# Moving the key-bias term of the attention scores from a broadcast matmul into the projection matmul and the first transpose group

A Trainium2 kernel in raw Bass, reviewed for correctness before it was run.

## The reference

~~~python
import numpy as np
import jax
import jax.numpy as jnp
def _softmax(x, axis=-1):
    return jax.nn.softmax(x, axis=axis)
def _gelu(x):
    return jax.nn.gelu(x, approximate=True)
def _silu(x):
    return jax.nn.silu(x)
def _sigmoid(x):
    return jax.nn.sigmoid(x)
def _layernorm(x, axis=-1, eps=1e-05):
    m = jnp.mean(x, axis=axis, keepdims=True)
    v = jnp.var(x, axis=axis, keepdims=True)
    return (x - m) / jnp.sqrt(v + eps)
def _scatter_add(tgt, idx, src, axis=0):
    return tgt.at[idx].add(src)
def _segment_sum(src, seg, n):
    return jax.ops.segment_sum(src, seg, n)
kernel_name = 'mk_xattn_ffn_d1_seqx_r8_71bc03'
def setup_inputs(seed: int=0):
    np.random.seed(seed)
    _w = jnp.asarray
    def _rec_inputs():
        import jax
        import jax.numpy as jnp
        _rk = jax.random.key(seed)
        x = -0.0003929 + 0.9999 * jax.random.normal(jax.random.fold_in(_rk, 1), (16, 128, 128), jnp.float32)
        _lenS = 128 - jax.random.randint(jax.random.fold_in(_rk, 7), (16,), 0, max(1, 128 // 4) + 1, jnp.int32)
        _lenS2 = 128 - jax.random.randint(jax.random.fold_in(_rk, 8), (16,), 0, max(1, 128 // 4) + 1, jnp.int32)
        _ctx_1024P = jax.random.normal(jax.random.fold_in(_rk, 11), (16, 16, 128), jnp.float32)
        _ctx_1024c = jax.random.dirichlet(jax.random.fold_in(_rk, 511), 0.3 * jnp.ones((16,), jnp.float32), (16, 128))
        _ctx_1024t = jnp.einsum('bsk,bkd->bsd', _ctx_1024c, _ctx_1024P)
        _ctx_1024t = _ctx_1024t * jax.lax.rsqrt(jnp.mean(jnp.square(_ctx_1024t)) + 1e-12) * 0.953939
        ctx_1024 = 2.81802e-05 + 1.00001 * (_ctx_1024t + 0.3 * jax.random.normal(jax.random.fold_in(_rk, 611), (16, 128, 128), jnp.float32))
        return (x, ctx_1024)
    x, ctx_1024 = _rec_inputs()
    def _L0_xattn_setup():
        import jax, jax.numpy as jnp
        import numpy as np
        D_MODEL = 128
        H = 16
        HEAD_DIM = D_MODEL // H
        D_K = 64
        D_V = 64
        key = jax.random.key(seed)
        ks = jax.random.split(key, 11)
        B, L = (4, 512)
        s_in = 1.0 / np.sqrt(HEAD_DIM)
        s_out = 1.0 / np.sqrt(H * D_V)
        return {'Q': jax.random.normal(ks[0], (B, L, D_MODEL), jnp.float32), 'K': jax.random.normal(ks[1], (B, L, D_MODEL), jnp.float32), 'V': jax.random.normal(ks[2], (B, L, D_MODEL), jnp.float32), 'Wq': jax.random.normal(ks[3], (HEAD_DIM, D_K), jnp.float32) * s_in, 'bq': jnp.zeros((D_K,), jnp.float32), 'Wk': jax.random.normal(ks[4], (HEAD_DIM, D_K), jnp.float32) * s_in, 'bk': jnp.zeros((D_K,), jnp.float32), 'Wv': jax.random.normal(ks[5], (HEAD_DIM, D_V), jnp.float32) * s_in, 'bv': jnp.zeros((D_V,), jnp.float32), 'Wo': jax.random.normal(ks[6], (H * D_V, D_MODEL), jnp.float32) * s_out, 'bo': jnp.zeros((D_MODEL,), jnp.float32)}
    _L0_xattn_all = _L0_xattn_setup()
    _L0_xattn_in = {k: v for k, v in _L0_xattn_all.items() if k in ('Wq', 'bq', 'Wk', 'bk', 'Wv', 'bv', 'Wo', 'bo')}
    del _L0_xattn_all
    def _L0_ffn_setup():
        import jax, jax.numpy as jnp
        import numpy as np
        E = 8
        K = 2
        D = 128
        F = 512
        def _selected_matmul(inp, weight, scales, one_hot):
            wq = weight * scales
            all_out = jnp.einsum('mk,bkn->bmn', inp, wq)
            return jnp.einsum('bm,bmn->mn', one_hot, all_out)
        key = jax.random.key(seed)
        ks = jax.random.split(key, 8)
        inputs = jax.random.normal(ks[0], (1, 256, D), dtype=jnp.float32)
        router_w = jax.random.normal(ks[1], (D, E), dtype=jnp.float32) * 0.02
        wv = jax.random.normal(ks[2], (E, D, F), dtype=jnp.float32) * 0.02
        sv = jax.random.uniform(ks[3], (E, 1, F), dtype=jnp.float32, minval=0.5, maxval=1.5)
        w = jax.random.normal(ks[4], (E, D, F), dtype=jnp.float32) * 0.02
        s = jax.random.uniform(ks[5], (E, 1, F), dtype=jnp.float32, minval=0.5, maxval=1.5)
        w1 = jax.random.normal(ks[6], (E, F, D), dtype=jnp.float32) * 0.02
        s1 = jax.random.uniform(ks[7], (E, 1, D), dtype=jnp.float32, minval=0.5, maxval=1.5)
        return {'inputs': inputs, 'router_w': router_w, 'wv': wv, 'sv': sv, 'w': w, 's': s, 'w1': w1, 's1': s1}
    _L0_ffn_all = _L0_ffn_setup()
    _L0_ffn_in = {k: v for k, v in _L0_ffn_all.items() if k in ('router_w', 'wv', 'sv', 'w', 's', 'w1', 's1')}
    del _L0_ffn_all
    return {'x': x, 'ctx_1024': ctx_1024, 'L0_xattn_Wq': _L0_xattn_in['Wq'], 'L0_xattn_bq': _L0_xattn_in['bq'], 'L0_xattn_Wk': _L0_xattn_in['Wk'], 'L0_xattn_bk': _L0_xattn_in['bk'], 'L0_xattn_Wv': _L0_xattn_in['Wv'], 'L0_xattn_bv': _L0_xattn_in['bv'], 'L0_xattn_Wo': _L0_xattn_in['Wo'], 'L0_xattn_bo': _L0_xattn_in['bo'], 'L0_ffn_router_w': _L0_ffn_in['router_w'], 'L0_ffn_wv': _L0_ffn_in['wv'], 'L0_ffn_sv': _L0_ffn_in['sv'], 'L0_ffn_w': _L0_ffn_in['w'], 'L0_ffn_s': _L0_ffn_in['s'], 'L0_ffn_w1': _L0_ffn_in['w1'], 'L0_ffn_s1': _L0_ffn_in['s1']}
def reference(x, ctx_1024, L0_xattn_Wq, L0_xattn_bq, L0_xattn_Wk, L0_xattn_bk, L0_xattn_Wv, L0_xattn_bv, L0_xattn_Wo, L0_xattn_bo, L0_ffn_router_w, L0_ffn_wv, L0_ffn_sv, L0_ffn_w, L0_ffn_s, L0_ffn_w1, L0_ffn_s1):
    import jax
    import jax.numpy as jnp
    def _L0_xattn_ref(Q, K, V, Wq, bq, Wk, bk, Wv, bv, Wo, bo):
        import jax, jax.numpy as jnp
        import numpy as np
        D_MODEL = 128
        H = 16
        HEAD_DIM = D_MODEL // H
        D_K = 64
        D_V = 64
        B, L, D = Q.shape
        Qr = Q.reshape(B, L, H, HEAD_DIM)
        Kr = K.reshape(B, L, H, HEAD_DIM)
        Vr = V.reshape(B, L, H, HEAD_DIM)
        Q_ = Qr @ Wq + bq
        K_ = Kr @ Wk + bk
        V_ = Vr @ Wv + bv
        scores = jnp.einsum('blhk,blgk->blhg', Q_, K_) / jnp.sqrt(jnp.float32(D_K))
        attn = jax.nn.softmax(scores, axis=-1)
        x = jnp.einsum('blhg,blgv->blhv', attn, V_)
        x = x.reshape(B, L, H * D_V)
        return x @ Wo + bo
    def _L0_ffn_ref(inputs, router_w, wv, sv, w, s, w1, s1):
        import jax, jax.numpy as jnp
        import numpy as np
        E = 8
        K = 2
        D = 128
        F = 512
        def _selected_matmul(inp, weight, scales, one_hot):
            wq = weight * scales
            all_out = jnp.einsum('mk,bkn->bmn', inp, wq)
            return jnp.einsum('bm,bmn->mn', one_hot, all_out)
        B, S, Dm = inputs.shape
        x = inputs.reshape(B * S, Dm)
        logits = jnp.dot(x.astype(jnp.float32), router_w)
        probs = jax.nn.softmax(logits, axis=-1)
        expert_gate, expert_index = jax.lax.top_k(probs, K)
        xb = jnp.repeat(x, K, axis=0)
        one_hot = jax.nn.one_hot(expert_index.reshape(-1), E, axis=0)
        v = _selected_matmul(xb, wv, sv, one_hot)
        y = jax.nn.gelu(_selected_matmul(xb, w, s, one_hot))
        out = _selected_matmul(v * y, w1, s1, one_hot)
        out = out.reshape(B, S, K, Dm)
        out = jnp.sum(expert_gate.reshape(B, S, K, 1) * out, axis=2)
        return out
    x = x + _L0_xattn_ref(_layernorm(x, axis=-1), ctx_1024, ctx_1024, L0_xattn_Wq, L0_xattn_bq, L0_xattn_Wk, L0_xattn_bk, L0_xattn_Wv, L0_xattn_bv, L0_xattn_Wo, L0_xattn_bo)
    x = x + _L0_ffn_ref(_layernorm(x, axis=-1), L0_ffn_router_w, L0_ffn_wv, L0_ffn_sv, L0_ffn_w, L0_ffn_s, L0_ffn_w1, L0_ffn_s1)
    return x
_drawn_inputs = setup_inputs
def setup_inputs(seed=0):
    import zlib
    import numpy as np
    out = dict(_drawn_inputs(seed))
    spreads = {'L0_xattn_bq': (0.0, 0.1),
     'L0_xattn_bk': (0.0, 0.1),
     'L0_xattn_bv': (0.0, 0.1),
     'L0_xattn_bo': (0.0, 0.1)}
    factors = {}
    for name, (base, spread) in spreads.items():
        noise = np.random.default_rng([zlib.crc32(name.encode()), seed]).standard_normal(out[name].shape)
        drawn = base * np.exp(spread * noise) if base else spread * noise
        out[name] = jnp.asarray(drawn.astype(out[name].dtype))
    for name, factor in factors.items():
        out[name] = (out[name] * factor).astype(out[name].dtype)
    return out
~~~

## The kernel before

This version passed the check below.

Parts that the change does not touch are left out, as marked.

~~~python
import math
from contextlib import ExitStack
import concourse.bass as bass
from concourse import mybir
ALU = mybir.AluOpType
ACT = mybir.ActivationFunctionType
AX_X = mybir.AxisListType.X
F32 = mybir.dt.float32
I32 = mybir.dt.int32
U32 = mybir.dt.uint32
P = 128
NT = 16
G = 4
NG = NT // G
H = 16
HD = 8
DK = 64
E = 8
F = 512
FC = F // P
TOP = 2
ROWW = P + 2
TOKENS = NT * P
REGION = TOKENS + P
TILES = (TOP * TOKENS + E * (P - 1)) // P
SPARE = TOP * G
assert SPARE >= TILES - TOP * TOKENS // P
EARLY_G = NG // 2
EARLY = -(-(TOP * TOKENS * EARLY_G // NG - E * (P - 1)) // P)
MID_G = NG - 1
MID = -(-(TOP * TOKENS * MID_G // NG - E * (P - 1)) // P)
MIDDLE = MID - EARLY
LEFT = TILES - MID
DONE = (NT - 4, NT - 2, NT)
LEVELS = len(DONE)
COVER = [(TOP * TOKENS * t // NT + E * (P - 1)) // P for t in DONE[:-1]]
KEPT = 3
SENT = TILES - KEPT
OWNERS = 27
LAST = NT - DONE[-2]
assert COVER[-1] <= SENT and LAST * TOP == G
assert REGION % P == 0
ROWS = E * REGION + SPARE * P
NOWHERE = 1 << 20
XB = 18
EPS = 1e-5
SCALE = DK ** -0.5
def xattn_moe_kernel(nc, x, ctx, Wq, bq, Wk, bk, Wv, bv, Wo, bo, router_w, wv, sv, w, s, w1, s1, out):
    stack = ExitStack()
    with stack:
        def sb(name, shape, dt=F32):
            return stack.enter_context(nc.sbuf_tensor(name, shape, dt))
        def sem(name):
            return stack.enter_context(nc.semaphore(name))
        bank = [stack.enter_context(nc.psum_tensor(f"bank{i}", [P, 512], F32)) for i in range(8)]
# ... lines 56 to 68 left out
        routed = nc.dram_tensor("routed", [ROWS, ROWW], F32, kind="Internal").ap()
        expert_out = nc.dram_tensor("expert_out", [TOP * TOKENS, P], F32, kind="Internal").ap()
        ident = sb("ident", [P, P])
        ones = sb("ones", [P, P])
        before = sb("before", [P, P])
# ... lines 74 to 84 left out
        v9 = sb("v9", [HD + 1, 2 * DK])
        qT = sb("qT", [DK, HD + 1])
        kT = sb("kT", [DK, HD + 1])
        vT = sb("vT", [P, HD + 1])
        qT_rep = sb("qT_rep", [DK, H, HD])
        bq_rep = sb("bq_rep", [DK, P])
        wv2 = sb("wv2", [P, 2 * HD + 1])
        wo_sb = sb("wo_sb", [P, HD, P])
        out_bias = sb("out_bias", [HD + 1, P])
        bias_col = sb("bias_col", [P, 1])
        o_projT = sb("o_projT", [P, P])
        out_biasT = sb("out_biasT", [P, HD])
        q_proj = sb("q_proj", [P, HD + 1, H])
        wq_sum = sb("wq_sum", [DK, 1])
        o_proj = sb("o_proj", [P, P])
        router = sb("router", [P, E])
        x_sb = sb("x_sb", [P, NT, P])
        ctx_sb = sb("ctx_sb", [P, NT, P])
        ctx_ig = sb("ctx_ig", [P, NT, HD, H])
        stats = sb("stats", [P, NT, 6])
        mv = sb("mv", [P, NT, 2])
        rstd = sb("rstd", [P, NT])
        shift = sb("shift", [P, NT])
        vtmp = sb("vtmp", [P, NT])
        xn = sb("xn", [P, 2, P])
        xnT = sb("xnT", [P, G, P])
        qk = sb("qk", [P, 2, HD, H * H])
        neg_max = sb("neg_max", [P, 2, H])
        scoresT = sb("scoresT", [P, 2, P])
        shifted = sb("shifted", [P, 2, H, H])
        probs = sb("probs", [P, 2, H, H])
        rowsum = sb("rowsum", [P, 2, H])
        rowinv = sb("rowinv", [P, 2, H])
        pv = sb("pv", [P, 2, H, H, HD])
        zT = sb("zT", [P, 2, P])
        mv2 = sb("mv2", [P, NT, 2])
        vtmp2 = sb("vtmp2", [P, G])
        centre2 = sb("centre2", [P, G])
        root_p = sb("root_p", [P, G])
        sum2 = sb("sum2", [P, NT])
        squares = sb("squares", [P, 2, P])
        rstd2 = sb("rstd2", [P, G])
        shift2 = sb("shift2", [P, G])
        rows_of = [sb(f"rows{b}", [P, G, TOP, ROWW]) for b in range(3)]
        dest = sb("dest", [P, NT, TOP])
        gates_of = [sb(f"gates{b}", [P, G, TOP]) for b in range(3)]
        xn2 = sb("xn2", [P, G, P])
        xn2T = sb("xn2T", [P, G, P])
        top8 = sb("top8", [P, G, E])
        order = sb("order", [P, G, E], U32)
        r2 = sb("r2", [P, G, E + TOP])
        r3 = sb("r3", [P, G, E + TOP])
        pick = sb("pick", [P, TOP, G, E])
        picked_of = [sb(f"picked{b}", [P, E, G + 1]) for b in range(2)]
        runs = sb("runs", [P, E, G + 1])
# ... lines 140 to 181 left out
        v_tile = sb("v_tile", [P, 2, F])
        yo = sb("yo", [P, XB, P])
        token_rows = sb("token_rows", [P, LAST * P + 1])
        kept_dest = sb("kept_dest", [P, KEPT])
        not_before = after_attention(LAST * P + 1)
        whose = ctx_sb[:, 0:KEPT * LAST, :].rearrange("p (n m) d -> p n (m d)", n=KEPT)
        sv_rows = sb("sv_rows", [E * FC, P])
        sv_col = sb("sv_col", [P, E * FC])
        s1_sb = wo_sb[:, :, :].rearrange("p c n -> p (c n)")
        act_sb = sb("act_sb", [P, 2, F])
        hid = sb("hid", [P, 2, F])
        xs_i = xs[:, :, :].bitcast(I32)
        got = [pv[:, g // 2, (g % 2) * HD:(g % 2 + 1) * HD, :, :].rearrange("p g h i -> p (g h i)")
               for g in range(NG)]
        fin = qk[:, :, :, :].rearrange("p a (q i) s -> p (a q) (i s)", q=2)
        ld_small, ld_wo, ld_bo, ld_router, ld_sv = (sem(n) for n in (
            "ld_small", "ld_wo", "ld_bo", "ld_router", "ld_sv"))
        ld_x = [sem(f"ld_x{g}") for g in range(NG)]
        ld_ctx = [sem(f"ld_ctx{g}") for g in range(NG)]
        ld_wv, ld_wg, ld_gs, ld_w1, ld_s1 = (sem(n) for n in ("ld_wv", "ld_wg", "ld_gs", "ld_w1", "ld_s1"))
        pool_set = sem("pool_set")
        setup_pe, setup_dve, setup_step = sem("setup_pe"), sem("setup_dve"), sem("setup_step")
        ln1_mv, ln1_rstd, ln1_shift = sem("ln1_mv"), sem("ln1_rstd"), sem("ln1_shift")
        ln1_eps, ln1_centre = sem("ln1_eps"), sem("ln1_centre")
        ln1_stats = sem("ln1_stats")
        ctx_turned = sem("ctx_turned")
        xn_ready, xnT_psum, xnT_ready = sem("xn_ready"), sem("xnT_psum"), sem("xnT_ready")
        q_psum, qk_ready = sem("q_psum"), sem("qk_ready")
        sT_psum, sT_ready = sem("sT_psum"), sem("sT_ready")
        s_psum, max_ready, s_shifted = sem("s_psum"), sem("max_ready"), sem("s_shifted")
        p_ready, sum_ready, inv_ready, p_normed = (sem(n) for n in ("p_ready", "sum_ready", "inv_ready", "p_normed"))
        pv_pool, pv_dve = sem("pv_pool"), sem("pv_dve")
        zT_psum, zT_ready, o_psum, x2_ready = (sem(n) for n in ("zT_psum", "zT_ready", "o_psum", "x2_ready"))
        sv_ready, bias_psum = sem("sv_ready"), sem("bias_psum")
        w1_scaled = sem("w1_scaled")
        mean2_ready = sem("mean2_ready")
        mv2_ready, eps2_ready, rstd2_ready, centre2_ready, shift2_ready = (
            sem(n) for n in ("mv2_ready", "eps2_ready", "rstd2_ready", "centre2_ready", "shift2_ready"))
        xn2_ready, carry_ready, meta_ready = sem("xn2_ready"), sem("carry_ready"), sem("meta_ready")
        rows_ready, xn2T_psum, xn2T_ready, logits_psum = (
            sem(n) for n in ("rows_ready", "xn2T_psum", "xn2T_ready", "logits_psum"))
        logits_shifted, logits_exp, picked_ready, gates_ready, rank_psum, pos_ready = (
            sem(n) for n in ("logits_shifted", "logits_exp", "picked_ready", "gates_ready", "rank_psum", "pos_ready"))
        route_step = sem("route_step")
        scattered = [[sem(f"scattered{g}_{b}") for b in range(2)] for g in range(NG)]
        counts_psum, counts_read, table_step, early_ready, mid_ready, table_ready, spared = (
            sem(n) for n in ("counts_psum", "counts_read", "table_step", "early_ready", "mid_ready", "table_ready", "spared"))
        pool_table, left_ready = sem("pool_table"), sem("left_ready")
        prefilled = [sem(f"prefilled{g}") for g in range(NG)]
        xs_loaded = [sem(f"xs_loaded{b}") for b in range(XB)]
        y_sent = [sem(f"y_sent{b}") for b in range(XB)]
        xsT_psum, xsT_ready, gate_psum, val_psum = (
            sem(n) for n in ("xsT_psum", "xsT_ready", "gate_psum", "val_psum"))
        g_tile_ready, v_tile_ready = sem("g_tile_ready"), sem("v_tile_ready")
        act_ready, hid_ready, y_psum, yo_ready = (sem(n) for n in ("act_ready", "hid_ready", "y_psum", "yo_ready"))
        CHUNKS = [(0, 4), (4, 4), (8, 4), (12, 2), (14, 2)]
        AFTER = (0, 0, 0, 1, 2)
# ... lines 239 to 243 left out
        POOL_SET, EPS_SET = 17, 8
        SHARES = {3: 4, 6: 8, 7: 6, 10: 8, 11: 6}
        assert sum(SHARES.values()) == E * FC
        AHEAD = 2
        POOL_KEYS = 11
        NORM, LOGITS, PLACES = 6, 7, 8
        EARLY_TABLE = EARLY_G * G + 3
        POOL_TILES = NT - 2
        def sends(n):
            return {9: 2, 10: 3, 11: 5, 12: G * TOP} if n < EARLY_G - 1 else {9: 2, 11: G * TOP}
        def tile_at(g, j, lag):
            t = g * G + (AHEAD + j - lag)
            if isinstance(t, int) and not 0 <= t < NT:
                return None
            return t, (AHEAD + j - lag) % 2
        def quarter_of(j, lag):
            return (AHEAD + j - lag) % G
        def q_bank(b):
            return bank[1 + 4 * b]
        def group_at(g, j, lag):
# ... lines 264 to 273 left out
        def second_on(t):
            return not isinstance(t, int) or t >= 2
        def first_on(t):
            return not isinstance(t, int) or t >= 1
        STEADY = range(-G, NT - AHEAD)
        def got_of(t0, many):
            return got[t0 // G][:, t0 % G * TOP * P:(t0 % G + many) * TOP * P].rearrange("p (t n) -> p t n", t=many)
        def values(eng, t, b, g0, g1):
            many = g1 - g0
            keys = ctx_sb[:, t, :].rearrange("p (g i) -> p g i", g=H)
            return eng.tensor_tensor(pv[:, b, g0:g1, :, :],
                                     probs[:, b, :, g0:g1].rearrange("p h g -> p g h").unsqueeze(3).to_broadcast([P, many, H, HD]),
                                     keys[:, g0:g1, :].unsqueeze(2).to_broadcast([P, many, H, HD]), ALU.mult)
        def landed(eng, n):
            for half in scattered[n]:
# ... lines 289 to 332 left out
        SMALL = ((q9[0:HD, :], Wq), (k9[0:HD, :], Wk), (q9[HD:HD + 1, :], bq.unsqueeze(0)),
# ... lines 334 to 336 left out
        with nc.Block() as block:
            @block.sync
            def _(sp):
# ... lines 340 to 364 left out
                for n in range(NG):
                    rows = blocks[:, n * G * P:(n + 1) * G * P, :].rearrange("e (p r) w -> p e (r w)", p=P)
                    sp.dma_start(rows, pad_rows[:, :, :].rearrange("p r w -> p (r w)").unsqueeze(1).to_broadcast([P, E, G * ROWW])).then_inc(
                        prefilled[n], 16)
                kept_rows = expert_out[TOP * P * DONE[-2]:, :].rearrange("(p r) d -> p r d", p=P)
# ... lines 370 to 407 left out
            def _(pool):
# ... lines 409 to 444 left out
                for g in range(NG):
                    if g == 1:
                        for n in range(SPARE):
                            spare_tile(n)
                        pool.iota(token_rows[:, :], pattern=[[TOP, LAST * P + 1]], base=DONE[-2] * P * TOP, channel_multiplier=0,
                                  allow_small_or_imprecise_dtypes=True).then_inc(tokens_set, 1)
                    at = slice(g * G, g * G + G)
                    pool.wait_ge(ln1_mv, g * G + G)
# ... lines 453 to 523 left out
                for t in STEADY:
                    step(t // G, t % G)
                left_table(False)
                scatters(NG - 2, 0, 2)
                second_rstd(NG - 1, 0, G - 1, NG)
                scatters(NG - 2, 2, 4)
                second_rstd(NG - 1, G - 1, G, NG + 1)
                scatters(NG - 2, 4, 6)
                left_table(True)
                scatters(NG - 2, 6, G * TOP)
                scatters(NG - 1, 0, G * TOP)
# ... lines 535 to 548 left out
                for t in range(SENT):
# ... lines 550 to 552 left out
                    pool.indirect_dma_start(
                        out=expert_out[:, :],
                        out_offset=bass.IndirectOffsetOnAxis(ap=xs_i[:, t % XB, P:P + 1], axis=0),
                        in_=yo[:, t % XB, :], in_offset=None,
                        bounds_check=last_dest, oob_is_err=False).then_inc(y_sent[t % XB], 16)
                    if 0 <= t - OWNERS < KEPT:
                        owners(t - OWNERS)
            @block.scalar
            def _(act):
# ... lines 562 to 567 left out
                act.dma_start(wo_sb[:, :, :], Wo.rearrange("(c p) n -> p c n", p=P)).then_inc(ld_wo, 16)
                act.dma_start(out_bias[HD:HD + 1, :], bo.unsqueeze(0)).then_inc(ld_bo, 16)
                act.dma_start(sv_rows[:, :], sv.rearrange("e a (c p) -> (e a c) p", p=P)).then_inc(ld_sv, 16)
                act.dma_start(router[:, :], router_w).then_inc(ld_router, 16)
                def turn(g):
                    at = slice(g * G, g * G + G)
                    act.wait_ge(ld_ctx[g], 16)
                    nc.scalar.copy(ctx_ig[:, at, :, :],
                                   ctx_sb[:, at, :].rearrange("p t (h i) -> p t i h", h=H)).then_inc(ctx_turned, 1)
                def load_gelu():
                    nc.scalar.activation(pause_act[:, :], eps[:, 0:1], ACT.Gelu_apprx_tanh)
                def step(g, j):
                    if a := tile_at(g, j, 1):
                        exponentials(a[0])
                    if a := tile_at(g, j, 3):
                        residual(a[0])
                        second_mean(a[0])
                        second_squares(a[0])
                    if a := group_at(g, j, LOGITS):
                        normed(a[0], G // 2)
                    if a := tile_at(g, j, 0):
                        t, b = a
                        act.wait_ge(sT_psum, t + 1)
                        if first_on(t):
                            act.wait_ge(s_psum, t)
                        nc.scalar.copy(scoresT[:, :, :].rearrange("p c t -> p (c t)"),
                                       bank[2][:, 0:2 * P]).then_inc(sT_ready, 1)
                    for n, turns in enumerate(((-1, 0), (-1, 3), (0, 0), (0, 1))):
                        if (g, j) == turns:
                            turn(n)
                    if a := group_at(g, j, LOGITS):
                        turned(a[0])
                    if a := group_at(g, j, PLACES):
                        logits_exponentials(a[0])
                        rows_but_gates(a[0])
                    if a := tile_at(g, j, -2):
                        t, b = a
                        act.wait_ge(xnT_psum, t + 1)
                        if t >= G:
                            act.wait_ge(s_psum, t - (G - 1))
                        nc.scalar.copy(xnT[:, quarter_of(j, -2), :], bank[0][:, 0:P]).then_inc(xnT_ready, 1)
                    if g * G + j in SHARES:
                        value_scales(g * G + j)
                    if a := group_at(g, j, NORM):
                        normed(a[0], 0, G // 2)
                    if a := tile_at(g, j, 2):
                        z_turned(a[0])
                    if a := tile_at(g, j, -3):
                        first_normed(a[0])
                    if a := group_at(g, j, PLACES):
                        gates_in(a[0])
                def value_scales(now):
                    if now == min(SHARES):
                        act.wait_ge(ld_w1, 16)
                        act.wait_ge(sv_ready, 1)
                    first = sum(SHARES[n] for n in SHARES if n < now)
                    for c in range(first, first + SHARES[now]):
                        chunk = w1_sb[:, c * P:c * P + P]
                        nc.scalar.activation(chunk, chunk, ACT.Copy, scale=sv_col[:, c:c + 1]).then_inc(w1_scaled, 1)
                def first_normed(t):
                    if t % G == 0:
                        act.wait_ge(ln1_shift, t // G + 1)
                    if second_on(t):
                        act.wait_ge(xnT_psum, t - 1)
                    nc.scalar.activation(xn[:, t % 2, :], x_sb[:, t, :], ACT.Identity, scale=rstd[:, t:t + 1],
                                         bias=shift[:, t:t + 1]).then_inc(xn_ready, 1)
                def z_turned(t):
                    if t == 0:
                        act.wait_ge(bias_psum, 1)
                        nc.scalar.copy(bias_col[:, :], bank[6][:, 64:65])
                    act.wait_ge(zT_psum, t + 1)
                    if second_on(t):
                        act.wait_ge(o_psum, t - 1)
                    nc.scalar.copy(zT[:, t % 2, :], bank[4][:, 0:P]).then_inc(zT_ready, 1)
                def residual(t):
                    act.wait_ge(o_psum, t + 1)
# ... lines 644 to 653 left out
                def gates_in(n):
                    rows, gates = rows_of[set_of(n)], gates_of[set_of(n)]
                    act.wait_ge(gates_ready, n + 1)
                    nc.scalar.copy(rows[:, :, :, P + 1], gates[:, :, :]).then_inc(meta_ready, 1)
                def exponentials(t):
                    act.wait_ge(s_shifted, t + 1)
                    if second_on(t):
                        act.wait_ge(pv_pool, t - 1)
# ... lines 662 to 671 left out
                def turned(n):
                    act.wait_ge(xn2T_psum, n + 2)
                    act.wait_ge(logits_psum, n + 1)
                    nc.scalar.copy(xn2T[:, :, :].rearrange("p t n -> p (t n)"), bank[6][:, :]).then_inc(xn2T_ready, 1)
                def rows_but_gates(n):
                    act.wait_ge(xn2_ready, n * G + G)
# ... lines 678 to 681 left out
                    for k in range(TOP):
                        nc.scalar.copy(rows[:, :, k, 0:P], xn2[:, :, :]).then_inc(rows_ready, 1)
                    nc.scalar.copy(rows_i[:, :, :, P], dest[:, bass.ds(n * G, G), :]).then_inc(meta_ready, 1)
                def logits_exponentials(n):
                    act.wait_ge(logits_shifted, n + 1)
                    nc.scalar.activation(r3[:, :, :], r2[:, :, :], ACT.Exp).then_inc(logits_exp, 1)
                def value_weights(t, c):
# ... lines 689 to 696 left out
                    if second_on(t):
                        act.wait_ge(val_psum, t - 1)
                    nc.scalar.copy(v_tile[:, c % 2, :], v_sb[:, bass.ds(at, F)]).then_inc(v_tile_ready, 1)
                def rows_turned(t, c):
                    act.wait_ge(xsT_psum, t + 1)
                    nc.scalar.copy(xsT[:, c % 2, :], bank[0][:, 0:P]).then_inc(xsT_ready, 1)
                def gelu(t, c):
                    act.wait_ge(gate_psum, t + 1)
# ... lines 705 to 765 left out
            def _(pe):
                pe.sem_inc(logits_psum, 1)
                pe.sem_inc(xn2T_psum, 1)
                def keep_warm(many, at=bank[7]):
                    for _ in range(many):
                        nc.tensor.matmul(at[:, 0:P], ident[:, :], ident[:, :], start=True, stop=True)
                pe.wait_ge(pool_set, 2)
                keep_warm(9)
                pe.wait_ge(ld_small, 16 * len(SMALL))
                nc.tensor.transpose(bank[0][0:DK, 0:HD + 1], q9[:, :], ident[0:HD + 1, 0:HD + 1])
                nc.tensor.transpose(bank[0][0:DK, 16:17 + HD], k9[:, :], ident[0:HD + 1, 0:HD + 1])
                nc.tensor.transpose(bank[0][:, 32:33 + HD], v9[:, :], ident[0:HD + 1, 0:HD + 1]).then_inc(setup_pe, 1)
                keep_warm(6)
                pe.wait_ge(setup_dve, 1)
                nc.tensor.matmul(bank[1][:, 0:HD + 1], qT_rep[:, :, :].rearrange("p h i -> p (h i)"), kT[:, :],
                                 start=True, stop=True)
                nc.tensor.matmul(bank[1][:, 16:17 + HD], bq_rep[:, :], kT[:, :], start=True, stop=True).then_inc(setup_pe, 1)
                keep_warm(4)
                pe.wait_ge(setup_dve, 2)
                def value_product():
                    pe.wait_ge(ld_sv, 16)
                    nc.tensor.transpose(bank[6][:, 0:E * FC], sv_rows[:, :], ident[0:E * FC, 0:E * FC])
                    pe.wait_ge(ld_wo, 16)
                    many = 2 * HD + 1
                    for c in range(HD):
                        mm = nc.tensor.matmul(bank[4][:, c * many:(c + 1) * many], wo_sb[:, c, :], wv2[:, :],
                                              start=True, stop=True)
                    mm.then_inc(setup_pe, 1)
                def value_turned():
                    pe.wait_ge(setup_dve, 4)
                    nc.tensor.transpose(bank[7][:, 0:P], o_projT[:, :], ident[:, :])
                    nc.tensor.transpose(bank[7][0:HD, P:2 * P], out_biasT[:, :], ident[:, :]).then_inc(setup_pe, 1)
                def step(g, j):
                    t_now = g * G + j
                    if a := tile_at(g, j, -1):
                        t, b = a
                        pe.wait_ge(xnT_ready, t + 1)
                        if second_on(t):
                            pe.wait_ge(qk_ready, t - 1)
                        elif t == 0:
                            pe.wait_ge(setup_dve, 3)
                        nc.tensor.matmul(q_bank(b)[:, 0:P], xnT[:, quarter_of(j, -1), :],
                                         q_proj[:, 0:HD, :].rearrange("p i h -> p (i h)"),
                                         start=True, stop=True).then_inc(q_psum, 1)
                    if isinstance(g, int) and (g, j) == (-1, AHEAD):
                        value_product()
                    if a := tile_at(g, j, -2):
                        t, b = a
                        pe.wait_ge(xn_ready, t + 1)
                        if first_on(t):
                            pe.wait_ge(xnT_ready, t)
                        nc.tensor.transpose(bank[0][:, 0:P], xn[:, b, :], ident[:, :]).then_inc(xnT_psum, 1)
                        if isinstance(t, int) and t < 2:
                            keep_warm(2)
                    if a := tile_at(g, j, 0):
                        t, b = a
                        if first_on(t):
                            pe.wait_ge(sT_ready, t)
                        pe.wait_ge(qk_ready, t + 1)
                        for c in range(2):
                            part = bank[2][:, c * P:(c + 1) * P]
                            for i in range(HD):
                                mm = nc.tensor.matmul(part, qk[:, b, i, c * P:(c + 1) * P], ident[:, :],
                                                      start=(i == 0), stop=(i == HD - 1), is_transpose=True)
                        mm.then_inc(sT_psum, 1)
                    if a := group_at(g, j, LOGITS):
                        second_turn(a[0])
                    if a := tile_at(g, j, 0):
                        t, b = a
                        if first_on(t):
                            pe.wait_ge(s_shifted, t)
                        nc.tensor.matmul(bank[3][:, 0:H * H], xnT[:, quarter_of(j, 0), :],
                                         q_proj[:, HD, :].unsqueeze(2).to_broadcast([P, H, H]), start=True, stop=False)
                    if a := group_at(g, j, PLACES):
                        places(a[0])
                    if a := tile_at(g, j, 2):
                        value_sum(a[0])
                    if a := tile_at(g, j, 0):
                        t, b = a
                        pe.wait_ge(sT_ready, t + 1)
                        for c in range(2):
                            mm = nc.tensor.matmul(bank[3][:, c * P:(c + 1) * P], scoresT[:, c, :], ident[:, :],
                                                  start=False, stop=(c == 1), is_transpose=True)
                        mm.then_inc(s_psum, 1)
                    if a := group_at(g, j, LOGITS):
                        router_product(a[0])
                    if a := tile_at(g, j, 2):
                        output_sum(a[0])
                    if t_now == EARLY_TABLE:
                        counts(EARLY_G)
                    if isinstance(g, int) and (g, j) == (-1, 3):
                        value_turned()
                    if isinstance(g, int) and (g, j) == (0, G - 1):
                        pe.wait_ge(ld_router, 16)
                def value_sum(t):
                    if not first_on(t):
                        pe.wait_ge(sv_ready, 1)
                        pe.wait_ge(ld_bo, 16)
                        nc.tensor.matmul(bank[6][:, 64:65], out_bias[:, :], ones[0:HD + 1, 0:1],
                                         start=True, stop=True).then_inc(bias_psum, 1)
                    pe.wait_ge(pv_dve, t + 1)
                    if t < POOL_TILES:
                        pe.wait_ge(pv_pool, t + 1)
                    if first_on(t):
                        pe.wait_ge(x2_ready, t)
                    for key in range(H):
                        if t == NT - 1 and key == H // 2:
                            pe.wait_ge(pv_dve, NT + 1)
                        mm = nc.tensor.matmul(bank[4][:, 0:P], pv[:, t % 2, key, :, :].rearrange("p h i -> p (h i)"), ident[:, :],
                                              start=(key == 0), stop=(key == H - 1), is_transpose=True)
                    mm.then_inc(zT_psum, 1)
                def output_sum(t):
                    pe.wait_ge(zT_ready, t + 1)
                    o = bank[4][:, P:2 * P]
                    nc.tensor.matmul(o, zT[:, t % 2, :], o_proj[:, :], start=True, stop=False)
                    nc.tensor.matmul(o, bias_col[:, :].to_broadcast([P, P]), ident[:, :], start=False, stop=False,
                                     is_transpose=True)
                    nc.tensor.matmul(o, ident[:, :], x_sb[:, t, :], start=False, stop=True).then_inc(o_psum, 1)
                def second_turn(n):
                    pe.wait_ge(xn2T_ready, n + 1)
                    for m in range(G):
                        pe.wait_ge(xn2_ready, n * G + (m + 1))
                        mm = nc.tensor.transpose(bank[6][:, m * P:m * P + P], xn2[:, m, :], ident[:, :])
                    mm.then_inc(xn2T_psum, 1)
                def router_product(n):
# ... lines 891 to 894 left out
                    for m in range(G):
                        mm = nc.tensor.matmul(bank[7][:, m * E:m * E + E], xn2T[:, m, :], router[:, :],
                                              start=True, stop=True)
                    mm.then_inc(logits_psum, 1)
                def places(n):
                    pe.wait_ge(picked_ready, n + 1)
                    rank = bank[7][:, 64:64 + G * E]
                    nc.tensor.matmul(rank, before[:, :], picked_at(n), start=True, stop=False)
                    nc.tensor.matmul(rank, ones[:, :], runs[:, :, 0:G].rearrange("p e t -> p t e"),
                                     start=False, stop=True).then_inc(rank_psum, 1)
                def counts(groups):
                    pe.wait_ge(carry_ready, groups)
                    pe.wait_ge(pos_ready, groups + 1)
                    if groups == NG:
                        nc.tensor.matmul(bank[7][:, 128:128 + LEVELS * E], ones[:, :],
                                         runs[:, :, 0:G + 1:G // (LEVELS - 1)].rearrange("p e t -> p t e"),
                                         start=True, stop=True).then_inc(counts_psum, 1)
                    else:
                        nc.tensor.matmul(bank[7][:, 128:128 + E], ones[:, :], carry_at(groups), start=True, stop=True).then_inc(counts_psum, 1)
                found = {}
                def weights_of(t, c):
# ... lines 916 to 918 left out
                def turn_rows(t, c, r):
                    pe.wait_ge(xs_loaded[c % XB], uses(r, c) * 16)
                    if first_on(t):
                        pe.wait_ge(xsT_ready, t)
                    nc.tensor.transpose(bank[0][:, 0:P], xs[:, c % XB, 0:P], ident[:, :]).then_inc(xsT_psum, 1)
                def products(t, c, ahead=True, halves=(0, 1)):
                    pe.wait_ge(g_tile_ready, t + 1)
                    pe.wait_ge(v_tile_ready, t + 1)
# ... lines 927 to 929 left out
                    elif t == 0:
                        pe.wait_ge(s_shifted, NT)
                    elif t == 1:
                        pe.wait_ge(x2_ready, NT)
# ... lines 934 to 1004 left out
            def _(dve):
# ... lines 1006 to 1044 left out
                v.scalar_tensor_tensor(q_proj[:, :, :], bank[1][:, 16:17 + HD].unsqueeze(2).to_broadcast([P, HD + 1, H]),
                                       SCALE / P, q_proj[:, :, :], ALU.mult, ALU.add).then_inc(setup_dve, 1)
                for n in range(1, 2):
                    statistics(n)
# ... lines 1049 to 1059 left out
                CHAIN = 15
                def step(g, j):
                    if a := tile_at(g, j, 0):
                        t, b = a
                        if isinstance(t, int) and t in (0, G):
                            dve.wait_ge(ctx_turned, 1 if t == 0 else NG)
                        dve.wait_ge(q_psum, t + 1)
                        if second_on(t):
                            dve.wait_ge(sT_psum, t - 1)
                        v.tensor_tensor(qk[:, b, :, :].rearrange("p i (h g) -> p i h g", h=H),
                                        q_bank(b)[:, 0:P].rearrange("p (i h) -> p i h", i=HD).unsqueeze(3).to_broadcast([P, HD, H, H]),
                                        ctx_ig[:, t, :, :].unsqueeze(2).to_broadcast([P, HD, H, H]),
                                        ALU.mult).then_inc(qk_ready, 1)
                    if a := tile_at(g, j, 1):
                        if a[0] == 0:
# ... lines 1075 to 1090 left out
                def maximum(t):
                    b = t % 2
                    dve.wait_ge(s_psum, t + 1)
                    scores = bank[3][:, 0:H * H].rearrange("p (h g) -> p h g", h=H)
                    v.tensor_reduce(neg_max[:, b, :], scores, AX_X, ALU.max, negate=True).then_inc(max_ready, 1)
                    dve.wait_ge(max_ready, t + 1)
                    if second_on(t):
                        dve.wait_ge(p_ready, t - 1)
                    v.tensor_tensor(shifted[:, b, :, :], scores,
                                    neg_max[:, b, :].unsqueeze(2).to_broadcast([P, H, H]), ALU.add).then_inc(s_shifted, 1)
                def value_share(t, first=POOL_KEYS, end=H):
                    dve.wait_ge(p_normed, t + 1)
# ... lines 1103 to 1105 left out
                def normalise(t):
# ... lines 1107 to 1112 left out
                    v.tensor_tensor(probs[:, b, :, :], probs[:, b, :, :],
                                    rowinv[:, b, :].unsqueeze(2).to_broadcast([P, H, H]), ALU.mult).then_inc(p_normed, 1)
                def wide(x):
                    return x.unsqueeze(2).to_broadcast
# ... lines 1117 to 1148 left out
                def positions(n):
# ... lines 1150 to 1156 left out
                    v.tensor_tensor(slot_of[:, :, :, :], pick[:, :, :, :],
                                    rank.unsqueeze(1).to_broadcast([P, TOP, G, E]), ALU.mult).then_inc(route_step, 1)
                    dve.wait_ge(route_step, n * CHAIN + 12)
                    v.reciprocal(r_inv, r_sum).then_inc(route_step, 1)
# ... lines 1161 to 1296 left out
                def add_pairs(n):
                    two, part, _ = pair_of(n)
                    dve.wait_ge(got_rows[n], 16)
                    v.tensor_tensor(part, two[:, :, 0, :], two[:, :, 1, :], ALU.add).then_inc(pair_sum, 1)
                def add_rows(n):
                    _, part, at = pair_of(n)
                    dve.wait_ge(pair_sum, n + 1)
                    v.tensor_tensor(at, at, part, ALU.add).then_inc(fin_ready, 1)
                FINAL = {33: (lambda: add_pairs(0),), 34: (lambda: add_rows(0),), 35: (lambda: add_pairs(1),),
                         36: (lambda: add_rows(1), lambda: add_pairs(2)), 37: (lambda: add_rows(2),)}
# ... lines 1307 to 1312 left out
                dve.wait_ge(kept_psum, 1)
                v.tensor_tensor(at, part, bank[7][:, 0:LAST * P].rearrange("p (t d) -> p t d", t=LAST), ALU.add).then_inc(fin_ready, 1)
_INS = ['x', 'ctx_1024', 'L0_xattn_Wq', 'L0_xattn_bq', 'L0_xattn_Wk', 'L0_xattn_bk', 'L0_xattn_Wv', 'L0_xattn_bv',
        'L0_xattn_Wo', 'L0_xattn_bo', 'L0_ffn_router_w', 'L0_ffn_wv', 'L0_ffn_sv', 'L0_ffn_w', 'L0_ffn_s',
        'L0_ffn_w1', 'L0_ffn_s1']
_OUTS = [((16, 128, 128), 'float32')]
def kernel(**inputs):
# ... lines 1320 to 1325 left out
    for name in _INS:
        a = _np.ascontiguousarray(inputs[name])
        arrays[f"in_{name}_dram"] = a
        args.append(nc.dram_tensor(f"in_{name}_dram", a.shape, _mybir.dt.from_np(a.dtype), kind="ExternalInput").ap())
    for i, (shape, dtype) in enumerate(_OUTS):
        dt = _mybir.dt.from_np(_np.dtype(dtype))
        args.append(nc.dram_tensor(f"out_{i}_dram", shape, dt, kind="ExternalOutput").ap())
# ... lines 1333 to 1337 left out
~~~

## The change

The score term that comes from the key bias used to cost a separate 256-column matmul into bank 3 for every tile. The change computes it as 16 extra columns of the query projection. ScalarE spreads those columns over the keys into `key_bias`, and a ninth transpose adds them into the accumulation in bank 2. The transposes back into bank 3 then start fresh, and `xnT` can be released as soon as the projection has read it.

~~~diff
--- before.py
+++ after.py
@@ -108,8 +108,9 @@
         vtmp = sb("vtmp", [P, NT])
         xn = sb("xn", [P, 2, P])
         xnT = sb("xnT", [P, G, P])
         qk = sb("qk", [P, 2, HD, H * H])
+        key_bias = sb("key_bias", [P, H * H])
         neg_max = sb("neg_max", [P, 2, H])
         scoresT = sb("scoresT", [P, 2, P])
         shifted = sb("shifted", [P, 2, H, H])
         probs = sb("probs", [P, 2, H, H])
@@ -205,9 +206,9 @@
         ln1_eps, ln1_centre = sem("ln1_eps"), sem("ln1_centre")
         ln1_stats = sem("ln1_stats")
         ctx_turned = sem("ctx_turned")
         xn_ready, xnT_psum, xnT_ready = sem("xn_ready"), sem("xnT_psum"), sem("xnT_ready")
-        q_psum, qk_ready = sem("q_psum"), sem("qk_ready")
+        q_psum, qk_ready, bias_ready = sem("q_psum"), sem("qk_ready"), sem("bias_ready")
         sT_psum, sT_ready = sem("sT_psum"), sem("sT_ready")
         s_psum, max_ready, s_shifted = sem("s_psum"), sem("max_ready"), sem("s_shifted")
         p_ready, sum_ready, inv_ready, p_normed = (sem(n) for n in ("p_ready", "sum_ready", "inv_ready", "p_normed"))
         pv_pool, pv_dve = sem("pv_pool"), sem("pv_dve")
@@ -603,10 +604,15 @@
                     if a := tile_at(g, j, -2):
                         t, b = a
                         act.wait_ge(xnT_psum, t + 1)
                         if t >= G:
-                            act.wait_ge(s_psum, t - (G - 1))
+                            act.wait_ge(q_psum, t - (G - 1))
                         nc.scalar.copy(xnT[:, quarter_of(j, -2), :], bank[0][:, 0:P]).then_inc(xnT_ready, 1)
+                    if a := tile_at(g, j, -1):
+                        t, b = a
+                        act.wait_ge(q_psum, t + 1)
+                        nc.scalar.copy(key_bias[:, :].rearrange("p (h g) -> p h g", h=H),
+                                       q_bank(b)[:, P:P + H].unsqueeze(2).to_broadcast([P, H, H])).then_inc(bias_ready, 1)
                     if g * G + j in SHARES:
                         value_scales(g * G + j)
                     if a := group_at(g, j, NORM):
                         normed(a[0], 0, G // 2)
@@ -803,10 +809,10 @@
                         if second_on(t):
                             pe.wait_ge(qk_ready, t - 1)
                         elif t == 0:
                             pe.wait_ge(setup_dve, 3)
-                        nc.tensor.matmul(q_bank(b)[:, 0:P], xnT[:, quarter_of(j, -1), :],
-                                         q_proj[:, 0:HD, :].rearrange("p i h -> p (i h)"),
+                        nc.tensor.matmul(q_bank(b)[:, 0:P + H], xnT[:, quarter_of(j, -1), :],
+                                         q_proj[:, :, :].rearrange("p i h -> p (i h)"),
                                          start=True, stop=True).then_inc(q_psum, 1)
                     if isinstance(g, int) and (g, j) == (-1, AHEAD):
                         value_product()
                     if a := tile_at(g, j, -2):
@@ -820,33 +826,32 @@
                     if a := tile_at(g, j, 0):
                         t, b = a
                         if first_on(t):
                             pe.wait_ge(sT_ready, t)
+                        pe.wait_ge(bias_ready, t + 1)
                         pe.wait_ge(qk_ready, t + 1)
                         for c in range(2):
                             part = bank[2][:, c * P:(c + 1) * P]
+                            nc.tensor.matmul(part, key_bias[:, c * P:(c + 1) * P], ident[:, :],
+                                             start=True, stop=False, is_transpose=True)
                             for i in range(HD):
                                 mm = nc.tensor.matmul(part, qk[:, b, i, c * P:(c + 1) * P], ident[:, :],
-                                                      start=(i == 0), stop=(i == HD - 1), is_transpose=True)
+                                                      start=False, stop=(i == HD - 1), is_transpose=True)
                         mm.then_inc(sT_psum, 1)
                     if a := group_at(g, j, LOGITS):
                         second_turn(a[0])
-                    if a := tile_at(g, j, 0):
-                        t, b = a
-                        if first_on(t):
-                            pe.wait_ge(s_shifted, t)
-                        nc.tensor.matmul(bank[3][:, 0:H * H], xnT[:, quarter_of(j, 0), :],
-                                         q_proj[:, HD, :].unsqueeze(2).to_broadcast([P, H, H]), start=True, stop=False)
                     if a := group_at(g, j, PLACES):
                         places(a[0])
                     if a := tile_at(g, j, 2):
                         value_sum(a[0])
                     if a := tile_at(g, j, 0):
                         t, b = a
                         pe.wait_ge(sT_ready, t + 1)
+                        if first_on(t):
+                            pe.wait_ge(s_shifted, t)
                         for c in range(2):
                             mm = nc.tensor.matmul(bank[3][:, c * P:(c + 1) * P], scoresT[:, c, :], ident[:, :],
-                                                  start=False, stop=(c == 1), is_transpose=True)
+                                                  start=True, stop=True, is_transpose=True)
                         mm.then_inc(s_psum, 1)
                     if a := group_at(g, j, LOGITS):
                         router_product(a[0])
                     if a := tile_at(g, j, 2):
~~~

## The check

The check is the build for the chip, then a run in the instruction-level simulator with its race detector on. The run must end, and the outputs must be finite and agree with the reference within bounds. The ways it can end:

A. it passes
B. a data race: two accesses to the same memory (SBUF, PSUM or DRAM) that nothing orders, a PSUM bank conflict among them
C. a semaphore race: a wait that different increments can meet, or an increment or clear that is not ordered with a wait and can change what the wait sees
D. deadlock or hang: instructions wait on each other for ever, whether the build finds the cycle, the simulator stops, or the run times out
E. NaN or inf turns up in an output or on the way
F. wrong values: finite, but they differ from the reference by more than the check allows
G. a read of memory that was never written or still holds another tile's data, or an access out of bounds
H. the build refuses the kernel: no space, an operand or instruction that the hardware rules do not allow, or a check of the builder such as low-precision accumulation
I. the chip stops the program with an error

## The review, before the run

Let s be the step. Lag 0 handles tile s+2, lag -1 tile s+3 and lag -2 tile s+4.

**Layout and numerics.** `q_proj` is `[P, HD+1, H]`, so the flattened moving operand has 144 columns. Columns 128..143 hold i = HD, which fits one bank. `key_bias` is (h g), the same order as `qk`, so the halves match. The term is constant over g, so softmax is insensitive to it. The new matmul at t = 0 still waits `setup_dve` 3, after the full `q_proj` write. Safe.

**PSUM groups.** In bank 2 each half opens with the `key_bias` transpose (`start=True`), then adds eight. The second half's start clears bits only after the first half is finished. In bank 3 each half is a single `start=True, stop=True` transpose, and nothing later adds to the first half. Safe.

**`key_bias`, one buffer.** ScalarE writes tile t in step t-3. Earlier in that step, lag 0 did `act.wait_ge(sT_psum, t + 1)` for tile t-1, so PE has finished reading tile t-1's copy. PE waits `bias_ready` t+1 before reading. Safe.

**`xnT` reuse.** The only remaining reader is the projection, and `act.wait_ge(q_psum, t - (G - 1))` covers tile t-4. Safe.

**Bank 3 reuse.** The `s_shifted` wait moved but still precedes the first write to bank 3. `places` and `value_sum` now run before it. Their visible waits are `picked_ready`, `sv_ready`, `ld_bo`, `pv_dve`, `pv_pool` and `x2_ready`, none of which needs it.

**Projection bank overwritten.** PE writes tile t over tile t-2. DVE's read is closed by `qk_ready` t-1. ScalarE's read is closed because PE's previous step waited `bias_ready` t-1 for tile t-2. Safe.

**Counts and deadlock.** `bias_ready` rises 16 times, for s = -3..12. PE step s needs s+3, which ScalarE gives in step s-1. That needs `q_psum` s+3 from the start of PE step s-1. No cycle.

**Space.** `key_bias` adds 1 KiB per partition and one semaphore is added. Buffers are already aliased (`fin` on `qk`, `got` on `pv`), so space may be tight. The visible sizes do not show an overflow.

**Least trusted: two readers of one projection bank.** For tile t, DVE reads `q_bank(b)[:, 0:P]` in the `qk` product after `dve.wait_ge(q_psum, t + 1)`. ScalarE now reads `q_bank(b)[:, P:P + H]` after `act.wait_ge(q_psum, t + 1)`. Both are the same bank (1 or 5) on all 128 partitions, and the same increment releases both.

No wait puts one read after the other. Before its read, ScalarE has waited `sT_psum` >= t, which covers only `qk` of tile t-1. Of `bias_ready` and `sT_psum`, DVE's product waits only `sT_psum` >= t-1, and PE's `bias_ready` wait for tile t comes later. The product covers 2048 elements per partition, about 2 µs, so overlap is plausible.

The Trainium skill's "PSUM — Partial Sum Buffer" page says that ScalarE and VectorE colliding in one bank and quadrant is an error. It includes read against read and disjoint columns, and says colliding readers mostly get wrong data.

In the visible code, each bank in the steady loop had a single evacuating engine: bank 4 ScalarE, banks 3 and 7 DVE, banks 1 and 5 DVE. This change breaks that pattern. A repair is for ScalarE to wait `qk_ready` t+1, with the copy moved later in its order. Another is to have DVE make the copy.

The doubt is whether the race detector counts two reads as a bank conflict. If it does not, nothing else found here fails.

A 0.41, B 0.48, C 0.01, D 0.02, E 0.01, F 0.01, G 0.01, H 0.04, I 0.01

Forecast: B

## The result

The version failed with a data race.

~~~text
PsumBankConflict: PSUM bank conflict (core 0): Activation READ(bank1) and the earlier DVE READ(bank1) both use PSUM bank 1, partitions 0-31, and nothing orders them: the earlier instruction is DVE instruction #33 and engine Activation is only synchronized with DVE instructions through #24. Two engines may not access one 2048-byte PSUM bank within the same 32-partition quadrant at the same time, reads included and whether or not their bytes overlap (here partitions 0-127 on DVE and 0-127 on Activation): the bank is one single-ported RAM per partition and the hardware does not arbitrate. On trn2 the NEFF runs to completion and NRT reports TRAINIUM_NC_ERROR_TYPE_PSUM_COLLISION (NRT_EXEC_COMPLETED_WITH_ERR, code 1004), a colliding read can return corrupted data and a colliding Activation or DVE write is mostly dropped; measured for every pairing of a PE write, an Activation read or write and a DVE read or write in one block, clean across quadrants and across banks. Order the two with a semaphore wait, or put them on different banks. (neuron-cc's scheduler fences such pairs, in a pass concourse does not run; Tile serializes the accesses to each PSUM bank.)
Prior Instruction I-5514 : DVE TensorTensor wait:S[q_psum]>=1 out=[dt.float32@qk_set:[[4096, 128], [1, 2048]]] in=[dt.float32@bank1_set:[[512, 128], [1, 128], [0, 16]], dt.float32@ctx_ig_set:[[2048, 128], [16, 8], [0, 16], [1, 16]]] op=AluOpType.mult  update:S[qk_ready]++1
Current Instruction I-1120 : ACT TensorCopy wait:S[q_psum]>=1 out=[dt.float32@key_bias_set:[[256, 128], [1, 256]]] in=[dt.float32@bank1_set+128:[[512, 128], [1, 16], [0, 16]]]  update:S[bias_ready]++1
~~~

## The repair

A later version passed the same check. Against the failing version:

~~~diff
--- before.py
+++ after.py
@@ -582,18 +582,21 @@
                         exponentials(a[0])
                     if a := tile_at(g, j, 3):
                         residual(a[0])
                         second_mean(a[0])
                         second_squares(a[0])
                     if a := group_at(g, j, LOGITS):
                         normed(a[0], G // 2)
                     if a := tile_at(g, j, 0):
                         t, b = a
+                        act.wait_ge(qk_ready, t + 1)
+                        nc.scalar.copy(key_bias[:, :].rearrange("p (h g) -> p h g", h=H),
+                                       q_bank(b)[:, P:P + H].unsqueeze(2).to_broadcast([P, H, H])).then_inc(bias_ready, 1)
                         act.wait_ge(sT_psum, t + 1)
                         if first_on(t):
                             act.wait_ge(s_psum, t)
                         nc.scalar.copy(scoresT[:, :, :].rearrange("p c t -> p (c t)"),
                                        bank[2][:, 0:2 * P]).then_inc(sT_ready, 1)
                     for n, turns in enumerate(((-1, 0), (-1, 3), (0, 0), (0, 1))):
                         if (g, j) == turns:
                             turn(n)
                     if a := group_at(g, j, LOGITS):
@@ -601,23 +604,18 @@
                     if a := group_at(g, j, PLACES):
                         logits_exponentials(a[0])
                         rows_but_gates(a[0])
                     if a := tile_at(g, j, -2):
                         t, b = a
                         act.wait_ge(xnT_psum, t + 1)
                         if t >= G:
                             act.wait_ge(q_psum, t - (G - 1))
                         nc.scalar.copy(xnT[:, quarter_of(j, -2), :], bank[0][:, 0:P]).then_inc(xnT_ready, 1)
-                    if a := tile_at(g, j, -1):
-                        t, b = a
-                        act.wait_ge(q_psum, t + 1)
-                        nc.scalar.copy(key_bias[:, :].rearrange("p (h g) -> p h g", h=H),
-                                       q_bank(b)[:, P:P + H].unsqueeze(2).to_broadcast([P, H, H])).then_inc(bias_ready, 1)
                     if g * G + j in SHARES:
                         value_scales(g * G + j)
                     if a := group_at(g, j, NORM):
                         normed(a[0], 0, G // 2)
                     if a := tile_at(g, j, 2):
                         z_turned(a[0])
                     if a := tile_at(g, j, -3):
                         first_normed(a[0])
                     if a := group_at(g, j, PLACES):
@@ -821,27 +819,28 @@
                         if first_on(t):
                             pe.wait_ge(xnT_ready, t)
                         nc.tensor.transpose(bank[0][:, 0:P], xn[:, b, :], ident[:, :]).then_inc(xnT_psum, 1)
                         if isinstance(t, int) and t < 2:
                             keep_warm(2)
                     if a := tile_at(g, j, 0):
                         t, b = a
                         if first_on(t):
                             pe.wait_ge(sT_ready, t)
-                        pe.wait_ge(bias_ready, t + 1)
                         pe.wait_ge(qk_ready, t + 1)
                         for c in range(2):
                             part = bank[2][:, c * P:(c + 1) * P]
-                            nc.tensor.matmul(part, key_bias[:, c * P:(c + 1) * P], ident[:, :],
-                                             start=True, stop=False, is_transpose=True)
                             for i in range(HD):
-                                mm = nc.tensor.matmul(part, qk[:, b, i, c * P:(c + 1) * P], ident[:, :],
-                                                      start=False, stop=(i == HD - 1), is_transpose=True)
+                                nc.tensor.matmul(part, qk[:, b, i, c * P:(c + 1) * P], ident[:, :],
+                                                 start=(i == 0), stop=False, is_transpose=True)
+                            if c == 0:
+                                pe.wait_ge(bias_ready, t + 1)
+                            mm = nc.tensor.matmul(part, key_bias[:, c * P:(c + 1) * P], ident[:, :],
+                                                  start=False, stop=True, is_transpose=True)
                         mm.then_inc(sT_psum, 1)
                     if a := group_at(g, j, LOGITS):
                         second_turn(a[0])
                     if a := group_at(g, j, PLACES):
                         places(a[0])
                     if a := tile_at(g, j, 2):
                         value_sum(a[0])
                     if a := tile_at(g, j, 0):
                         t, b = a
~~~

## Which parts matter

Each of these was run through the same check:

- the repair without its part at lines 830 to 830 (from `pe.wait_ge(bias_ready, t + 1)`) of the failing version: passed the check
- only the part of the repair at lines 610 to 614 (from `if a := tile_at(g, j, -1):`) of the failing version: deadlocked ("DeadlockException: Deadlock detected! / simulate(): machine quiescent with 16 timeline(s) still parked — deadlock: /   core 0 I-1122: parked on SemWait { wait: SyncWait { sync_type: semaphore, id: 135, ant_name: Some("sT_psum"), wait_mode: sem_ge_imm, wait_value: Some(1), wait_reg: None }, receive_overhead_ns: 8 }")
- the repair without its part at lines 591 to 591 (from `act.wait_ge(sT_psum, t + 1)`) of the failing version: deadlocked ("DeadlockException: Deadlock detected! / simulate(): machine quiescent with 40 timeline(s) still parked — deadlock: /   core 0 I-1122: parked on SemWait { wait: SyncWait { sync_type: semaphore, id: 135, ant_name: Some("sT_psum"), wait_mode: sem_ge_imm, wait_value: Some(1), wait_reg: None }, receive_overhead_ns: 8 }")
- the repair without its part at lines 834 to 838 (from `nc.tensor.matmul(part, key_bias[:, c * P:(c + 1) * P], ident[:, :],`) of the failing version: failed with a data race ("RaceCondition: Single-core race (core 0) / READ(key_bias) without proper synchronization with prior op WRITE(key_bias) which is Activation instruction #15, but this READ is only synchronized with Activation instructions through #14. / Prior Instruction I-1122 : ACT TensorCopy wait:S[qk_ready]>=1 out=[dt.float32@key_bias_set:[[256, 128], [1, 256]]] in=[dt.float32@bank1_set+128:[[512, 128], [1, 16], [0, 16]]]  update:S[bias_ready]++1")
- only the part of the repair at lines 591 to 591 (from `act.wait_ge(sT_psum, t + 1)`) of the failing version: failed with a data race, as before
- only the part of the repair at lines 830 to 830 (from `pe.wait_ge(bias_ready, t + 1)`) of the failing version: failed with a data race, as before

## Why

**The fault.** After the change, two engines read the projection bank of one tile, and one increment releases both. The PE matmul into `q_bank(b)[:, 0:P + H]` ends with `.then_inc(q_psum, 1)`. VectorE waits `dve.wait_ge(q_psum, t + 1)` and reads columns 0..127 for the `qk` product. ScalarE waits `act.wait_ge(q_psum, t + 1)` and reads columns 128..143 for the copy into `key_bias`. `q_bank(b)` is `bank[1 + 4 * b]`, so both reads hit one bank on all 128 partitions.

**Nothing orders the reads.**
- ScalarE after VectorE: ScalarE's own path to VectorE in the lag-0 block runs through `sT_psum`. When it copies tile t it has waited at most `sT_psum` >= t, which implies the `qk` products up to tile t-1 only.
- VectorE after ScalarE: the product for tile t waits `sT_psum` >= t-1. That implies the `bias_ready` copies up to tile t-2 only.

The message fits. Both printed instructions carry `wait:S[q_psum]>=1`, which is t = 0, hence b = 0 and bank 1. The product is VectorE instruction #33, while ScalarE is synchronized only through #24. The old code had no such pair: the bias term was a matmul into bank 3, and ScalarE had no read of the projection bank in the printed code.

**What the repair does.** It moves the ScalarE copy to the lag-0 block and puts `act.wait_ge(qk_ready, t + 1)` in front of it. `qk_ready` is raised by the product itself, so the copy starts after that tile's VectorE read is complete. The next VectorE read of the same bank, for tile t+2, needs `q_psum` t+3. PE raises that only after it has waited for `bias_ready` of tile t. This is a real order in both directions, so the repair cures the fault.

**Which parts matter.**
- Adding the new copy (line 591) alone leaves the old copy in place, and the data race remains.
- Removing the old copy (lines 610 to 614) alone deadlocks, and so does the repair without line 591. In both, no copy raises `bias_ready`. In PE's lag-0 block the wait on `bias_ready` stands before the transpose that raises `sT_psum`. By the code, ScalarE stands at `act.wait_ge(sT_psum, t + 1)` with value 1. The tool text printed shows an instruction, I-1122, parked on `sT_psum` with value 1 and does not name its engine; that it is ScalarE's wait, and PE's half, follow from the code.
- Dropping the early `pe.wait_ge(bias_ready, t + 1)` (line 830) is not part of the cure. Alone it leaves the race, and the repair without it passes.
- Lines 834 to 838 put the `key_bias` transpose last in each half and carry the replacement `bias_ready` wait. Without them, and with line 830 gone, nothing orders the read of `key_bias` after its write; the tool reports that race. By the code they are needed only because line 830 is dropped; keeping line 830 without them was not run.

The smallest repair suggested is therefore line 591 together with lines 610 to 614, keeping the old PE order. By the code it looks sound, but that pair was not run. Adding only the `qk_ready` wait at the old place, in the lag -1 block, was not run either.

**Not settled.** The check reports missing order and does not show that the two reads overlap in time. The run stopped at tile 0; the later tiles run the same lines. VectorE instruction #24 cannot be identified from the printed lines.

## On a chip

Yes, if the two reads overlap, which is plausible since one increment frees both and the product covers 2048 elements per partition. The Trainium skill's "PSUM — Partial Sum Buffer" page reports that ScalarE and VectorE reads of one bank and quadrant, disjoint columns included, raise `PSUM_COLLISION` (status 1004), and that colliding readers mostly get wrong data. The overlap itself is inferred from the code and was not measured for this kernel.

## The review in hindsight

The forecast B was right and named the exact pair. The deciding step was "No wait puts one read after the other", worked out in both directions: ScalarE has waited `sT_psum` >= t, covering products up to tile t-1, and VectorE waits only `sT_psum` >= t-1. The tool's "only synchronized with DVE instructions through #24", against #33, confirms the first of these at tile 0; the message does not print the other direction.

The first repair it offered, waiting `qk_ready` t+1 "with the copy moved later in its order", is what the later version does.

No run printed contradicts the checks it closed as safe. `key_bias` as a single buffer and the moved `s_shifted` wait are kept by the version that passed. The accumulation order in bank 2 is not: that version adds the `key_bias` transpose last in each half, so no passing run tested it first.

The remaining doubt, "whether the race detector counts two reads as a bank conflict", kept A at 0.41. The run settles it: the message says "reads included and whether or not their bytes overlap".

## What to carry to other kernels

When a change adds a reader to a PSUM bank, list every engine that reads or writes that bank and, for each pair, find the wait that puts one access after the other. Sharing the producer's semaphore orders both after the write but not against each other. Two unordered reads from ScalarE and VectorE in one bank and quadrant conflict even on disjoint columns. When the new reader is moved to wait on the other's completion, check that a consumer's wait still stands before the first read of its output, and that exactly one copy per tile raises the semaphore: of the six partial repairs run here, three raced, two deadlocked and one passed.
